# A change to a kernel

A Trainium2 kernel in raw Bass. Each change is traced through the code before it is run; then its result is given, and at the end why.

## The inputs

The reference program's inputs, by name, type and shape:

~~~text
dense_ctx: float32 [1024, 16]
ids: int32 [1024, 39]
tbl_0: float32 [125000, 16]
tbl_1: float32 [1000, 16]
tbl_2: float32 [1250, 16]
tbl_3: float32 [12500, 16]
tbl_4: float32 [1000, 16]
tbl_5: float32 [12500, 16]
tbl_6: float32 [125000, 16]
tbl_7: float32 [1000, 16]
tbl_8: float32 [125000, 16]
tbl_9: float32 [125000, 16]
tbl_10: float32 [12500, 16]
tbl_11: float32 [12500, 16]
tbl_12: float32 [1000, 16]
tbl_13: float32 [125000, 16]
tbl_14: float32 [1250, 16]
tbl_15: float32 [1250, 16]
tbl_16: float32 [12500, 16]
tbl_17: float32 [125000, 16]
tbl_18: float32 [125000, 16]
tbl_19: float32 [1250, 16]
tbl_20: float32 [1000, 16]
tbl_21: float32 [12500, 16]
tbl_22: float32 [125000, 16]
tbl_23: float32 [1250, 16]
tbl_24: float32 [12500, 16]
tbl_25: float32 [125000, 16]
tbl_26: float32 [12500, 16]
tbl_27: float32 [1000, 16]
tbl_28: float32 [1000, 16]
tbl_29: float32 [125000, 16]
tbl_30: float32 [1250, 16]
tbl_31: float32 [12500, 16]
tbl_32: float32 [125000, 16]
tbl_33: float32 [1250, 16]
tbl_34: float32 [1250, 16]
tbl_35: float32 [12500, 16]
tbl_36: float32 [1250, 16]
tbl_37: float32 [1250, 16]
tbl_38: float32 [125000, 16]
W_top1: float32 [272, 512]
b_top1: float32 [512]
W_top2: float32 [512, 256]
b_top2: float32 [256]
W_top3: float32 [256, 1]
L0_rec_W0: float32 [1521, 128]
L0_rec_W1: float32 [2496, 128]
L0_rec_W2: float32 [2496, 128]
L0_rec_b0: float32 [128]
L0_rec_b1: float32 [128]
L0_rec_b2: float32 [128]
~~~

## The kernel

This version passes the check below. Lines that stand in the diff are not repeated here, as marked.

~~~python
from contextlib import ExitStack
import concourse.bass as bass
from concourse import mybir
F32 = mybir.dt.float32
I32 = mybir.dt.int32
U32 = mybir.dt.uint32
ALU = mybir.AluOpType
ACT = mybir.ActivationFunctionType
AX = mybir.AxisListType
P = 128
B, F, D, L = 1024, 39, 16, 128
H = L // 2
NB = B // P
HD = D // 2
N = HD * P
BK = 512
NBK = N // BK
NST = 2 * NB
K = 3
SH = (F + 1) // 2
T0 = -(-SH // K)
# ... lines 22 to 40 stand in the diff
    w0_rows = nc.dram_tensor("w0_rows", [XR, F, L], F32, kind="Internal").ap()
    with ExitStack() as ctx:
        def sb(name, shape, dt=F32):
# ... lines 44 to 136 stand in the diff
            sp.dma_start(w0_cols[:, 0:F, :], w0v).then_inc(w0_copied, 16)
# ... lines 138 to 143 stand in the diff
                sp.dma_start(bias1[0:H, :], b1v[H:L, :]).then_inc(small_loaded, 16)
                sp.dma_start(bias1[H:L, :], b1v[0:H, :]).then_inc(small_loaded, 16)
                sp.dma_start(bias2[:, :], b2.rearrange("(l o) -> l o", o=1)).then_inc(small_loaded, 16)
# ... lines 147 to 323 stand in the diff
                    act.wait_ge(top_done, g + 1)
                    relu(hid1[:, m, n * BK:(n + 1) * BK], ps[g // 2][:, (g % 2) * BK:(g % 2 + 1) * BK],
                         bt1[:, m:m + 1], top_read)
                    g += 1
            for n in range(NBK):
                for m in range(M2 // P):
                    act.wait_ge(top_done, g + 1)
                    relu(hid2[:, m, n * BK:(n + 1) * BK], ps[(g % 8) // 2][:, (g % 2) * BK:(g % 2 + 1) * BK],
                         bt2[:, m:m + 1], top_read)
                    g += 1
            for n in range(NBK):
                act.wait_ge(top_done, g + 1)
                nc.scalar.activation(y[:, n * BK:(n + 1) * BK], ps[(g % 8) // 2][0:1, (g % 2) * BK:(g % 2 + 1) * BK],
                                     ACT.Copy).then_inc(top_read, 1)
# ... lines 338 to 406 stand in the diff
                        mm = nc.tensor.matmul(bank(g), w[:, m * P:(m + 1) * P], v[:, n * BK:(n + 1) * BK],
                                              start=(q == 0), stop=(q == len(parts) - 1))
                    mm.then_inc(top_done, 1)
                    g += 1
            for n in range(NBK):
                pe.wait_ge(top_read, (n + 1) * (M1 // P))
                for m in range(M2 // P):
                    if g - 8 >= (n + 1) * (M1 // P):
                        pe.wait_ge(top_read, g - 7)
                    for q in range(M1 // P):
                        mm = nc.tensor.matmul(bank(g), wt2[:, q, m * P:(m + 1) * P], hid1[:, q, n * BK:(n + 1) * BK],
                                              start=(q == 0), stop=(q == M1 // P - 1))
                    mm.then_inc(top_done, 1)
                    g += 1
            for n in range(NBK):
                pe.wait_ge(top_read, NBK * M1 // P + (n + 1) * (M2 // P))
                for q in range(M2 // P):
                    mm = nc.tensor.matmul(bank(g)[0:1, :], wt3[:, q:q + 1], hid2[:, q, n * BK:(n + 1) * BK],
                                          start=(q == 0), stop=(q == M2 // P - 1))
                mm.then_inc(top_done, 1)
                g += 1
_TBL = [f"tbl_{f}" for f in range(F)]
_INS = (["dense_ctx", "ids"] + _TBL + ["W_top1", "b_top1", "W_top2", "b_top2", "W_top3"]
        + ["L0_rec_W0", "L0_rec_W1", "L0_rec_W2", "L0_rec_b0", "L0_rec_b1", "L0_rec_b2"])
def kernel(**inputs):
    import numpy as _np
    import concourse.bacc as _bacc
    from concourse import mybir as _mybir
    from concourse.bass_utils import run_bass_kernel_spmd as _run
    nc = _bacc.Bacc("TRN2", target_bir_lowering=False, num_devices=1)
    arrays, aps = {}, {}
    for name in _INS:
        a = _np.ascontiguousarray(inputs[name])
        arrays[f"in_{name}_dram"] = a
        aps[name] = nc.dram_tensor(f"in_{name}_dram", a.shape, _mybir.dt.from_np(a.dtype), kind="ExternalInput").ap()
    out = nc.dram_tensor("out_0_dram", (B, 1), F32, kind="ExternalOutput").ap()
    args = [aps["dense_ctx"], aps["ids"], [aps[n] for n in _TBL]] + [aps[n] for n in _INS[2 + F:]]
    cin_tower(nc, *args, out)
    r = _run(nc, [arrays], core_ids=[0])
    return r.results[0]["out_0_dram"]
~~~

## The check

Each version is built for the chip and then run in the instruction-level simulator with its race detector on. The run must end, and the outputs must be finite and agree with the reference within bounds. A version can fail by a data race, a semaphore race, a deadlock, NaN or inf, wrong values, a read of memory that it has not written, or a refusal by the build. The simulator fills memory that was never written with NaN and refuses most reads of bytes that still belong to an earlier tile.

## Change 1, to the kernel above

~~~diff
--- before.py
+++ after.py
@@ -22,19 +22,59 @@
 R0 = K * F
 XR = F + T0 * K - 1
 T1 = -(-F // 2)
-RING = 5
 DN = 16
 M1, M2 = 512, 256
-HEAD = T0 + T1
+F32R = mybir.dt.float32r
+KINDS0 = "FDFFDFF"
+KINDS1 = "".join("G" if t % 2 == 0 else "D" if t % 6 == 3 else "F" for t in range(T1))
+KINDS = {0: KINDS0, 1: KINDS1, 2: KINDS1}
 ROUND = T0 + 2 * T1
 PAIR = 2 * ROUND
+HEAD = T0 + T1
+ROUND_KINDS = KINDS[0] + KINDS[2] + KINDS[1]
+HEAD_KINDS = KINDS[0] + KINDS[1]
+PAIR_KINDS = ROUND_KINDS + ROUND_KINDS
+LAST_KINDS = ROUND_KINDS + KINDS[2]
+RING = 4
+SPLIT_RING = 3
+XS_RING = 3
+LAG_SUB = 2
+LAG_READ = 3
+def kind(kinds, i):
+    return kinds[i] if i >= 0 else HEAD_KINDS[i + HEAD]
+def splits(kinds, i, which="DG"):
+    if i >= 0:
+        return sum(k in which for k in kinds[:i + 1])
+    return -sum(k in which for k in HEAD_KINDS[i + 1 + HEAD:])
+def total(which, j):
+    return sum(k in which for k in HEAD_KINDS) + j * sum(k in which for k in PAIR_KINDS)
 def slot(i):
     return i % RING if i >= 0 else (PAIR + i) % RING
+def split_slot(kinds, i):
+    n = splits(kinds, i) - 1
+    return n % SPLIT_RING if n >= 0 else (splits(PAIR_KINDS, PAIR - 1) + n) % SPLIT_RING
 def before(i):
     m = i - 1
     while slot(m) != slot(i):
         m -= 1
     return m
+def split_before(kinds, i):
+    m = i - 1
+    while m >= -HEAD and (kind(kinds, m) == "F" or split_slot(kinds, m) != split_slot(kinds, i)):
+        m -= 1
+    return m if m >= -HEAD else None
+def start(j):
+    return HEAD + PAIR * j
+def rows1(t):
+    return P if 2 * t + 1 < F else H
+def which_tile(kinds, i):
+    if i < 0:
+        i += HEAD
+        return (0, i) if i < T0 else (1, i - T0)
+    if kinds is LAST_KINDS and i >= ROUND:
+        return 2, i - ROUND
+    i %= ROUND
+    return (0, i) if i < T0 else (2, i - T0) if i < T0 + T1 else (1, i - T0 - T1)
 def cin_tower(nc, dense, ids, tables, w_top1, b_top1, w_top2, b_top2, w_top3, w0, w1, w2, b0, b1, b2, out):
     xT = nc.dram_tensor("xT", [NB, 2, XR, N], F32, kind="Internal").ap()
     w0_cols = nc.dram_tensor("w0_cols", [F, XR, L], F32, kind="Internal").ap()
@@ -44,93 +84,144 @@
             return ctx.enter_context(nc.sbuf_tensor(name, shape, dt))
         def sem(name):
             return ctx.enter_context(nc.semaphore(name))
-        ps = [ctx.enter_context(nc.psum_tensor(n, [P, N], F32)) for n in ("cur0", "cur1", "cur2", "spare")]
-        cur0, cur1, cur2, spare = ps
+        curA, curB, h1, h2 = [ctx.enter_context(nc.psum_tensor(n, [P, N], F32)) for n in ("curA", "curB", "h1", "h2")]
         ident = sb("ident", [P, P])
         idx = sb("idx", [P, F], I32)
         emb = sb("emb", [P, F * D])
-        xc = sb("xc", [F, 2, N])
+        dn = sb("dn", [P, NB, DN])
+        xc = sb("xc", [F, N])
         xk = sb("xk", [R0, N])
-        xs = sb("xs", [R0, T0, N])
+        xs = sb("xs", [R0, XS_RING, N])
         xr = sb("xr", [P, T1, N])
         z = sb("z", [P, RING, N])
-        h1 = sb("h1", [P, N])
-        h2 = sb("h2", [P, N])
+        zh = sb("zh", [P, SPLIT_RING, N], F32R)
+        zl = sb("zl", [P, SPLIT_RING, N], F32R)
         direct = sb("direct", [P, N])
         last = sb("last", [P, N])
-        w0s = sb("w0s", [P, T0, L])
-        w1s = sb("w1s", [P, T1, L])
-        w2s = sb("w2s", [P, T1, L])
+        zA = sb("zA", [P, B])
+        zB = sb("zB", [P, B])
+        sumA = sb("sumA", [P, P])
+        sumB = sb("sumB", [P, P])
         bias0 = sb("bias0", [P, 1])
         bias1 = sb("bias1", [P, 1])
         bias2 = sb("bias2", [P, 1])
-        zA = sb("zA", [P, B])
-        zB = sb("zB", [P, B])
-        zC = sb("zC", [DN, B])
-        sumA = sb("sumA", [P, P])
-        sumB = sb("sumB", [P, P])
-        w0t = z[:, 0, 0:T0 * L].rearrange("p (t l) -> p t l", t=T0)
-        dn = z[:, 1, 0:NB * DN].rearrange("p (j c) -> p j c", j=NB)
+        bt1 = sb("bt1", [P, M1 // P])
+        bt2 = sb("bt2", [P, M2 // P])
+        wt3 = sb("wt3", [P, M2 // P])
+        wf = {n: sb(f"wf{n}", [P, KINDS[n].count("F"), L]) for n in KINDS}
+        wh = {n: sb(f"wh{n}", [P, len(KINDS[n]) - KINDS[n].count("F"), L], F32R) for n in KINDS}
+        wl = {n: sb(f"wl{n}", [P, len(KINDS[n]) - KINDS[n].count("F"), L], F32R) for n in KINDS}
+        def full_at(n, t):
+            return KINDS[n][:t].count("F")
+        def split_at(n, t):
+            return t - full_at(n, t)
+        per = N // L
+        stage = {0: xr[:, 0:1, :].rearrange("p a (t l) -> p (a t) l", l=L)[:, 0:T0, :],
+                 1: xr[:, 2:2 + -(-T1 // per), :].rearrange("p a (t l) -> p (a t) l", l=L)[:, 0:T1, :],
+                 2: xr[:, 5:5 + -(-T1 // per), :].rearrange("p a (t l) -> p (a t) l", l=L)[:, 0:T1, :]}
+        w0t = xr[:, 1:2, :].rearrange("p a (t l) -> p (a t) l", l=L)[:, 0:T0, :]
+        emb1 = zB[:, 0:F * D]
         hid1 = xr[:, 0:M1 // P, :]
         hid2 = xr[:, 4:4 + M2 // P, :]
         y = xr[0:1, 6, :]
-        wA = sb("wA", [P, M1])
-        wB = sb("wB", [P, M1])
-        wC = sb("wC", [DN, M1])
-        wt2 = sb("wt2", [P, M1 // P, M2])
-        wt3 = sb("wt3", [P, M2 // P])
-        bt1 = sb("bt1", [P, M1 // P])
-        bt2 = sb("bt2", [P, M2 // P])
+        wA = xr[:, 7, 0:M1]
+        wB = xr[:, 7, M1:2 * M1]
+        wC = xr[0:DN, 8, 0:M1]
+        wt2 = xr[:, 9, :].rearrange("p (k n) -> p k n", n=M2)
+        zC = xr[0:DN, 10, :]
+        TOP_SLOTS = 11
         ident_zeroed = sem("ident_zeroed")
         ident_ready = sem("ident_ready")
         idx_loaded = sem("idx_loaded")
         gathered = sem("gathered")
+        emb_copied = sem("emb_copied")
         small_loaded = sem("small_loaded")
         weights_loaded = sem("weights_loaded")
         w0_copied = sem("w0_copied")
         w0_zeroed = sem("w0_zeroed")
         w0_loaded = sem("w0_loaded")
-        w0_ready = sem("w0_ready")
+        w0_summed = sem("w0_summed")
+        w_hi = sem("w_hi")
+        w_lo = sem("w_lo")
         transposed = sem("transposed")
         xc_copied = sem("xc_copied")
-        xT_written = sem("xT_written")
-        xs_loaded = sem("xs_loaded")
+        xT_written = [sem(f"xT_written{h}") for h in range(2)]
+        xk_loaded = sem("xk_loaded")
+        xs_loaded = [sem(f"xs_loaded{r}") for r in range(XS_RING)]
         xr_loaded = [sem(f"xr_loaded{q}") for q in range(T1 // 2)]
         z_ready = sem("z_ready")
+        hi_ready = sem("hi_ready")
+        lo_dve = sem("lo_dve")
+        lo_pool = sem("lo_pool")
         z_used = sem("z_used")
-        evac0 = sem("evac0")
-        evac1 = sem("evac1")
-        evac2 = sem("evac2")
+        read0 = sem("read0")
+        read1 = sem("read1")
+        read2 = sem("read2")
         sum_done = sem("sum_done")
         add_done = sem("add_done")
+        top_loaded = sem("top_loaded")
         dense_turned = sem("dense_turned")
         dense_copied = sem("dense_copied")
         top_done = sem("top_done")
         top_read = sem("top_read")
         out_written = sem("out_written")
         block = ctx.enter_context(nc.Block())
-        def first_tile(j):
-            return HEAD + PAIR * j
         @block.gpsimd
         def _(pool):
+            def load_ids(b):
+                pool.dma_start(idx[:, :], ids[bass.ds(b * P, P), :]).then_inc(idx_loaded, 16)
+            def gather(f, to):
+                nc.gpsimd.indirect_dma_start(
+                    out=to[:, f * D:(f + 1) * D], out_offset=None, in_=tables[f],
+                    in_offset=bass.IndirectOffsetOnAxis(ap=idx[:, f:f + 1].bitcast(U32), axis=0),
+                ).then_inc(gathered, 16)
+            def subtract(kinds, j, i):
+                if kind(kinds, i) == "G":
+                    r = rows1(which_tile(kinds, i)[1])
+                    q = split_slot(kinds, i)
+                    pool.wait_ge(hi_ready, total("DG", j) + splits(kinds, i))
+                    nc.gpsimd.tensor_tensor(zl[0:r, q, :], z[0:r, slot(i), :], zh[0:r, q, :],
+                                            ALU.subtract).then_inc(lo_pool, 1)
+            load_ids(0)
             nc.gpsimd.memset(ident[:], 1.0).then_inc(ident_zeroed, 1)
+            pool.wait_ge(idx_loaded, 16)
+            for f in range(F):
+                gather(f, emb)
             pool.wait_ge(ident_zeroed, 1)
             nc.gpsimd.affine_select(out=ident[:], in_=ident[:], compare_op=ALU.is_equal, fill=0.0, base=0,
                                     pattern=[[-1, P]], channel_multiplier=1).then_inc(ident_ready, 1)
-            def gather(j):
-                pool.dma_start(idx[:, :], ids[bass.ds(j * P, P), :]).then_inc(idx_loaded, 16)
-                pool.wait_ge(idx_loaded, 16 * (j + 1))
-                pool.nop(nofuse=True)
-                for f in range(F):
-                    nc.gpsimd.indirect_dma_start(
-                        out=emb[:, f * D:(f + 1) * D], out_offset=None, in_=tables[f],
-                        in_offset=bass.IndirectOffsetOnAxis(ap=idx[:, f:f + 1].bitcast(U32), axis=0),
-                    ).then_inc(gathered, 16)
-            gather(0)
-            with pool.Fori(1, NB) as j:
-                pool.wait_ge(gathered, 16 * F * j)
-                pool.wait_ge(transposed, 4 * j)
-                gather(j)
+            pool.wait_ge(gathered, 16 * F)
+            load_ids(1)
+            pool.wait_ge(idx_loaded, 32)
+            f = 0
+            while f < F - T1:
+                gather(f, emb1)
+                f += 1
+            for i in range(-HEAD, 0):
+                if i >= -T1:
+                    gather(f, emb1)
+                    f += 1
+                subtract(PAIR_KINDS, 0, i)
+            def turn(kinds, j, gathers):
+                f = 0
+                first, step = 22, (PAIR - 26) / F
+                for i in range(len(kinds)):
+                    subtract(kinds, j, i)
+                    if gathers and i == first:
+                        pool.wait_ge(gathered, 16 * F * (j + 2))
+                        pool.wait_ge(transposed, 4 * (j + 2))
+                        load_ids(j + 2)
+                    if gathers and i == first + 1:
+                        pool.wait_ge(idx_loaded, 16 * (j + 3))
+                        pool.nop(nofuse=True)
+                    while gathers and f < F and i >= first + 1 + f * step:
+                        gather(f, emb)
+                        f += 1
+                assert not gathers or f == F
+            with pool.Fori(0, NB - 2) as j:
+                turn(PAIR_KINDS, j, True)
+            turn(PAIR_KINDS, NB - 2, False)
+            turn(LAST_KINDS, NB - 1, False)
         @block.sync
         def _(sp):
             w0v = w0.rearrange("(f g) l -> f g l", f=F)
@@ -138,6 +229,13 @@
             sp.dma_start(w0_cols[:, F:XR, :], w0v[:, 0:XR - F, :]).then_inc(w0_copied, 16)
             sp.dma_start(w0_rows[0:F, :, :], w0v).then_inc(w0_copied, 16)
             sp.dma_start(w0_rows[F:XR, :, :], w0v[0:XR - F, :, :]).then_inc(w0_copied, 16)
+            full = P * (T1 - 1)
+            for w, n, cols in ((w1, 1, ((0, H, H), (H, 0, H))), (w2, 2, ((0, 0, L),))):
+                for to, fr, m in cols:
+                    sp.dma_start(stage[n][:, 0:T1 - 1, to:to + m],
+                                 w[0:full, fr:fr + m].rearrange("(t p) l -> p t l", p=P)).then_inc(weights_loaded, 16)
+                    sp.dma_start(stage[n][0:H, T1 - 1, to:to + m],
+                                 w[full:full + H, fr:fr + m]).then_inc(weights_loaded, 16)
             with nc.allow_non_contiguous_dma(reason="a few small columns"):
                 sp.dma_start(bias0[:, :], b0.rearrange("(l o) -> l o", o=1)).then_inc(small_loaded, 16)
                 b1v = b1.rearrange("(l o) -> l o", o=1)
@@ -147,177 +245,245 @@
                 sp.dma_start(bt1[:, :], b_top1.rearrange("(m p) -> p m", p=P)).then_inc(small_loaded, 16)
                 sp.dma_start(bt2[:, :], b_top2.rearrange("(m p) -> p m", p=P)).then_inc(small_loaded, 16)
                 sp.dma_start(wt3[:, :], w_top3.rearrange("(m p) o -> p (m o)", p=P)).then_inc(small_loaded, 16)
-                sp.dma_start(dn, dense.rearrange("(j p) c -> p j c", p=P)).then_inc(small_loaded, 16)
+                sp.dma_start(dn[:, :, :], dense.rearrange("(j p) c -> p j c", p=P)).then_inc(small_loaded, 16)
             sp.wait_ge(w0_copied, 64)
-            sp.wait_ge(w0_zeroed, 2)
+            sp.wait_ge(w0_zeroed, 1)
             for t in range(T0):
                 for k in range(K):
                     s = K * t + k
                     if s < SH:
                         cols = bass.AP(w0_cols.tensor, s * L, [[(XR + 1) * L, F], [1, L]])
-                        sp.dma_start(w0s[k:R0:K, t, :], cols).then_inc(w0_loaded, 16)
+                        sp.dma_start(stage[0][k:R0:K, t, :], cols).then_inc(w0_loaded, 16)
                     if 0 < s < SH:
                         rows = bass.AP(w0_rows.tensor, s * F * L, [[(F + 1) * L, F], [1, L]])
                         sp.dma_start(w0t[k:R0:K, t, :], rows).then_inc(w0_loaded, 16)
-            full = P * (T1 - 1)
-            for w, ws, cols in ((w1, w1s, ((0, H, H), (H, 0, H))), (w2, w2s, ((0, 0, L),))):
-                for to, fr, n in cols:
-                    sp.dma_start(ws[:, 0:T1 - 1, to:to + n],
-                                 w[0:full, fr:fr + n].rearrange("(t p) l -> p t l", p=P)).then_inc(weights_loaded, 16)
-                    sp.dma_start(ws[0:H, T1 - 1, to:to + n],
-                                 w[full:full + H, fr:fr + n]).then_inc(weights_loaded, 16)
-            def load_xs(j, half):
+            def load_xk(b, half):
                 for k in range(K):
-                    src = bass.AP(xT.tensor, (2 * j + half) * XR * N + k * N, [[N, F], [K * N, T0], [1, N]])
-                    sp.dma_start(xs[k:R0:K, :, :], src).then_inc(xs_loaded, 16)
-                    src = bass.AP(xT.tensor, (2 * j + half) * XR * N, [[N, F], [1, N]])
-                    sp.dma_start(xk[k:R0:K, :], src).then_inc(xs_loaded, 16)
-            def load_xr(q, j, half):
+                    src = bass.AP(xT.tensor, (2 * b + half) * XR * N, [[N, F], [1, N]])
+                    sp.dma_start(xk[k:R0:K, :], src).then_inc(xk_loaded, 16)
+            def load_xs(t, b, half):
+                for k in range(K):
+                    src = bass.AP(xT.tensor, ((2 * b + half) * XR + K * t + k) * N, [[N, F], [1, N]])
+                    sp.dma_start(xs[k:R0:K, t % XS_RING, :], src).then_inc(xs_loaded[t % XS_RING], 16)
+            def load_xr(q, b, half):
                 for par in range(2):
                     n = 2 if 4 * q + 2 + par < F else 1
-                    src = bass.AP(xT.tensor, (2 * j + half) * XR * N + (4 * q + par) * N,
-                                  [[0, H], [2 * N, n], [1, N]])
+                    src = bass.AP(xT.tensor, ((2 * b + half) * XR + 4 * q + par) * N, [[0, H], [2 * N, n], [1, N]])
                     sp.dma_start(xr[par * H:par * H + H, 2 * q:2 * q + n, :], src).then_inc(xr_loaded[q], 16)
-            def round_loads(s, base, j_next, half_next):
-                sp.wait_ge(xT_written, 32 * (j_next + 1))
-                sp.wait_ge(z_ready, base - T1)
-                load_xs(j_next, half_next)
+            def first_xs(b, half):
+                load_xk(b, half)
+                for t in range(XS_RING):
+                    load_xs(t, b, half)
+            def round_loads(s, j, i, b, half, b2, half2):
+                for t in range(XS_RING, T0):
+                    sp.wait_ge(z_ready, start(j) + i + t - XS_RING + 1)
+                    load_xs(t, b, half)
                 for q in range(T1 // 2):
-                    sp.wait_ge(z_ready, base + T0 + 2 * q + 2)
-                    load_xr(q, j_next, half_next)
-            sp.wait_ge(xT_written, 32)
-            load_xs(0, 0)
-            for q in range(T1 // 2):
+                    sp.wait_ge(z_ready, start(j) + i + T0 + 2 * q + 2)
+                    load_xr(q, b, half)
+                if b2 is not None:
+                    sp.wait_ge(xT_written[half2], 32 * (b2 + 1))
+                    first_xs(b2, half2)
+            sp.wait_ge(xT_written[0], 32)
+            first_xs(0, 0)
+            sp.wait_ge(w_lo, sum(len(k) - k.count("F") for k in KINDS.values()))
+            sp.wait_ge(w_hi, sum(len(k) for k in KINDS.values()))
+            for t in range(XS_RING, T0):
+                sp.wait_ge(z_ready, t - XS_RING + 1)
+                load_xs(t, 0, 0)
+                load_xr(t - XS_RING, 0, 0)
+            for q in range(T0 - XS_RING, T1 // 2):
                 load_xr(q, 0, 0)
-            sp.dma_start(wA[0:H, :], w_top1[H:2 * H, :]).then_inc(small_loaded, 16)
-            sp.dma_start(wA[H:P, :], w_top1[0:H, :]).then_inc(small_loaded, 16)
-            sp.dma_start(wB[:, :], w_top1[P:2 * P, :]).then_inc(small_loaded, 16)
-            sp.dma_start(wC[:, :], w_top1[2 * P:2 * P + DN, :]).then_inc(small_loaded, 16)
-            sp.dma_start(wt2[:, :, :], w_top2.rearrange("(k p) n -> p k n", p=P)).then_inc(small_loaded, 16)
+            sp.wait_ge(z_ready, T0)
+            sp.wait_ge(xT_written[1], 32)
+            first_xs(0, 1)
             with sp.Fori(0, NB - 1) as j:
-                round_loads(2 * j, first_tile(j), j, 1)
-                round_loads(2 * j + 1, first_tile(j) + ROUND, j + 1, 0)
-            round_loads(NST - 2, first_tile(NB - 1), NB - 1, 1)
+                round_loads(2 * j, j, 0, j, 1, j + 1, 0)
+                round_loads(2 * j + 1, j, ROUND, j + 1, 0, j + 1, 1)
+            round_loads(NST - 2, NB - 1, 0, NB - 1, 1, None, None)
+            sp.wait_ge(z_ready, start(NB - 1) + ROUND + TOP_SLOTS)
+            sp.dma_start(wA[0:H, :], w_top1[H:2 * H, :]).then_inc(top_loaded, 16)
+            sp.dma_start(wA[H:P, :], w_top1[0:H, :]).then_inc(top_loaded, 16)
+            sp.dma_start(wB[:, :], w_top1[P:2 * P, :]).then_inc(top_loaded, 16)
+            sp.dma_start(wC[:, :], w_top1[2 * P:2 * P + DN, :]).then_inc(top_loaded, 16)
+            sp.dma_start(wt2[:, :, :], w_top2.rearrange("(k p) n -> p k n", p=P)).then_inc(top_loaded, 16)
             sp.wait_ge(top_read, 14)
             sp.dma_start(out.rearrange("b o -> o b"), y).then_inc(out_written, 16)
             sp.wait_ge(out_written, 16)
         @block.vector
         def _(dve):
-            nc.vector.memset(w0s[:], 0.0).then_inc(w0_zeroed, 1)
-            nc.vector.memset(w0t, 0.0).then_inc(w0_zeroed, 1)
+            nc.vector.memset(xr[:, 0:2, :], 0.0).then_inc(w0_zeroed, 1)
+            def weight_lo(n, t, m):
+                dve.wait_ge(w_hi, m + 1)
+                dst, q = wl[n], split_at(n, t)
+                nc.vector.tensor_tensor(dst[:, q, :], stage[n][:, t, :], wh[n][:, q, :], ALU.subtract).then_inc(w_lo, 1)
             dve.wait_ge(w0_loaded, 16 * (2 * SH - 1))
-            nc.vector.tensor_tensor(w0s[:], w0s[:], w0t, ALU.add).then_inc(w0_ready, 1)
-            def product(base, i, a, b, rows):
-                dve.wait_ge(z_used, base + before(i) + 1)
-                nc.vector.tensor_tensor(z[0:rows, slot(i), :], a, b, ALU.mult).then_inc(z_ready, 1)
-            def layer0(base, i, s, half):
-                dve.wait_ge(xs_loaded, 32 * K * (s + 1))
-                for t in range(T0):
-                    product(base, i + t, xk[:, :], xs[:, t, :], R0)
-            def layer12(base, i, s, h):
-                for t in range(T1):
-                    if t % 2 == 0:
+            nc.vector.tensor_tensor(stage[0], stage[0], w0t, ALU.add).then_inc(w0_summed, 1)
+            m = 0
+            for n in (1, 2, 0):
+                for t in range(len(KINDS[n])):
+                    if KINDS[n][t] != "F":
+                        weight_lo(n, t, m)
+                    m += 1
+            def product(kinds, j, i, s):
+                n, t = which_tile(kinds, i)
+                m = before(i)
+                if m >= -HEAD and kind(kinds, m) == "G":
+                    dve.wait_ge(lo_pool, total("G", j) + splits(kinds, m, "G"))
+                if m >= -HEAD and kind(kinds, m) == "D":
+                    dve.wait_ge(lo_dve, total("D", j) + splits(kinds, m, "D"))
+                if m >= -HEAD and kind(kinds, m) == "F":
+                    dve.wait_ge(z_used, start(j) + m + 1)
+                if n == 0:
+                    if t == 0:
+                        dve.wait_ge(xk_loaded, 16 * K * (s + 1))
+                    r, loads = t % XS_RING, len(range(t % XS_RING, T0, XS_RING))
+                    dve.wait_ge(xs_loaded[r], 16 * K * (loads * s + t // XS_RING + 1))
+                    nc.vector.tensor_tensor(z[0:R0, slot(i), :], xk[:, :], xs[:, r, :], ALU.mult).then_inc(z_ready, 1)
+                else:
+                    if t == 0 and n == 1:
+                        dve.wait_ge(read0, 3 * (s + 1))
+                    if t == 0 and n == 2:
+                        dve.wait_ge(read1, 3 * (s + 1))
+                    if t % 2 == 0 and n == 1:
                         dve.wait_ge(xr_loaded[t // 2], 32 * (s + 1))
-                    rows = P if 2 * t + 1 < F else H
-                    product(base, i + t, xr[0:rows, t, :], h[0:rows, :], rows)
-            def sum_d(src, s, half, j, which, total, part):
-                dst = total[:, bass.ds(j * P, P)]
+                    r, h = rows1(t), h1 if n == 1 else h2
+                    nc.vector.tensor_tensor(z[0:r, slot(i), :], xr[0:r, t, :], h[0:r, :], ALU.mult).then_inc(z_ready, 1)
+            def subtract(kinds, j, i):
+                if i >= -HEAD and kind(kinds, i) == "D":
+                    n, t = which_tile(kinds, i)
+                    r = R0 if n == 0 else rows1(t)
+                    q = split_slot(kinds, i)
+                    dve.wait_ge(hi_ready, total("DG", j) + splits(kinds, i))
+                    nc.vector.tensor_tensor(zl[0:r, q, :], z[0:r, slot(i), :], zh[0:r, q, :],
+                                            ALU.subtract).then_inc(lo_dve, 1)
+            def sum_d(src, s, half, b, which, total_, part):
+                dst = total_[:, bass.ds(b * P, P)]
                 nc.vector.tensor_reduce(part[:] if half else dst, src[:].rearrange("p (d b) -> p b d", d=HD),
                                         AX.X, ALU.add).then_inc(sum_done, 1)
                 if half:
                     dve.wait_ge(sum_done, 2 * s + 1 + which)
                     nc.vector.tensor_tensor(dst, dst, part[:], ALU.add).then_inc(add_done, 1)
-            def round_(s, base, i, j, half):
-                layer0(base, i, s + 1, 1 - half)
-                dve.wait_ge(evac1, 3 * (s + 1))
-                sum_d(direct, s, half, j, 0, zA, sumA)
-                layer12(base, i + T0, s, h2)
-                dve.wait_ge(evac0, 3 * (s + 2))
-                for t in range(T1):
-                    if t == 8:
-                        dve.wait_ge(evac2, s + 1)
-                        sum_d(last, s, half, j, 1, zB, sumB)
-                    if t % 2 == 0:
-                        dve.wait_ge(xr_loaded[t // 2], 32 * (s + 2))
-                    rows = P if 2 * t + 1 < F else H
-                    product(base, i + T0 + T1 + t, xr[0:rows, t, :], h1[0:rows, :], rows)
-            dve.wait_ge(dense_turned, 1)
-            dve.wait_ge(w0_ready, 1)
-            dve.wait_ge(xs_loaded, 32 * K)
-            for t in range(HEAD):
-                if t == T0:
-                    dve.wait_ge(evac0, 3)
-                if t >= RING:
-                    dve.wait_ge(z_used, HEAD + before(t - HEAD) + 1)
-                if t < T0:
-                    nc.vector.tensor_tensor(z[0:R0, slot(t - HEAD), :], xk[:, :], xs[:, t, :],
-                                            ALU.mult).then_inc(z_ready, 1)
-                else:
-                    u = t - T0
-                    if u % 2 == 0:
-                        dve.wait_ge(xr_loaded[u // 2], 32)
-                    rows = P if 2 * u + 1 < F else H
-                    nc.vector.tensor_tensor(z[0:rows, slot(t - HEAD), :], xr[0:rows, u, :], h1[0:rows, :],
-                                            ALU.mult).then_inc(z_ready, 1)
+            def round_(kinds, s, j, i0, b, half):
+                for u in range(ROUND):
+                    i = i0 + u
+                    if u == T0:
+                        dve.wait_ge(read1, 3 * (s + 1))
+                        sum_d(direct, s, half, b, 0, zA, sumA)
+                    if u == T0 + T1 + 8:
+                        dve.wait_ge(read2, s + 1)
+                        sum_d(last, s, half, b, 1, zB, sumB)
+                    product(kinds, j, i, s if T0 <= u < T0 + T1 else s + 1)
+                    subtract(kinds, j, i - LAG_SUB)
+            for i in range(-HEAD, 0):
+                product(PAIR_KINDS, 0, i, 0)
+                subtract(PAIR_KINDS, 0, i - LAG_SUB)
             with dve.Fori(0, NB - 1) as j:
-                round_(2 * j, first_tile(j), 0, j, 0)
-                round_(2 * j + 1, first_tile(j), ROUND, j, 1)
-            base = first_tile(NB - 1)
-            round_(NST - 2, base, 0, NB - 1, 0)
-            dve.wait_ge(evac1, 3 * NST)
+                round_(PAIR_KINDS, 2 * j, j, 0, j, 0)
+                round_(PAIR_KINDS, 2 * j + 1, j, ROUND, j, 1)
+            round_(LAST_KINDS, NST - 2, NB - 1, 0, NB - 1, 0)
+            for i in range(ROUND, ROUND + T1 + LAG_SUB):
+                if i < ROUND + T1:
+                    product(LAST_KINDS, NB - 1, i, NST - 1)
+                subtract(LAST_KINDS, NB - 1, i - LAG_SUB)
+            dve.wait_ge(read1, 3 * NST)
             sum_d(direct, NST - 1, 1, NB - 1, 0, zA, sumA)
-            layer12(base, ROUND, NST - 1, h2)
-            dve.wait_ge(evac2, NST)
+            dve.wait_ge(read2, NST)
             sum_d(last, NST - 1, 1, NB - 1, 1, zB, sumB)
         @block.scalar
         def _(act):
-            def copy_xc(j):
-                if j is not 0:
-                    act.wait_ge(xT_written, 32 * j)
-                for r in range(4):
-                    act.wait_ge(transposed, 4 * j + r + 1)
-                    nc.scalar.activation(xc[:, r // 2, (r % 2) * BK:(r % 2 + 1) * BK],
-                                         spare[0:F, (r % 2) * BK:(r % 2 + 1) * BK], ACT.Copy).then_inc(xc_copied, 1)
-                act.wait_ge(xc_copied, 4 * (j + 1))
-                to = [xT[bass.ds(j, 1), :, 0:F, :], xT[bass.ds(j, 1), :, F:XR, :]]
-                act.dma_start(to[0].rearrange("o h f c -> (o f) h c"), xc[:, :, :]).then_inc(xT_written, 16)
-                act.dma_start(to[1].rearrange("o h f c -> (o f) h c"),
-                              xc[0:XR - F, :, :]).then_inc(xT_written, 16)
+            def weight_hi(n, t):
+                if KINDS[n][t] == "F":
+                    dst = wf[n][:, full_at(n, t), :]
+                else:
+                    dst = wh[n][:, split_at(n, t), :]
+                r = P if n == 0 else rows1(t)
+                nc.scalar.activation(dst[0:r, :], stage[n][0:r, t, :], ACT.Copy).then_inc(w_hi, 1)
+            act.wait_ge(weights_loaded, 16 * 6)
+            for n in (1, 2, 0):
+                if n == 0:
+                    act.wait_ge(w0_summed, 1)
+                for t in range(len(KINDS[n])):
+                    weight_hi(n, t)
+            def hi(kinds, j, i):
+                if kind(kinds, i) != "F":
+                    n, t = which_tile(kinds, i)
+                    r = R0 if n == 0 else rows1(t)
+                    act.wait_ge(z_ready, start(j) + i + 1)
+                    m = split_before(kinds, i)
+                    if m is not None:
+                        act.wait_ge(z_used, start(j) + m + 1)
+                    nc.scalar.activation(zh[0:r, split_slot(kinds, i), :], z[0:r, slot(i), :],
+                                         ACT.Copy).then_inc(hi_ready, 1)
+            def copy_xc(b, half, cur):
+                if half == 1:
+                    act.wait_ge(xT_written[0], 32 * (b + 1))
+                elif b is not 0:
+                    act.wait_ge(xT_written[1], 32 * b)
+                for r in range(2):
+                    act.wait_ge(transposed, 4 * b + 2 * half + r + 1)
+                    nc.scalar.activation(xc[:, r * BK:(r + 1) * BK], cur[0:F, r * BK:(r + 1) * BK],
+                                         ACT.Copy).then_inc(xc_copied, 1)
+                act.wait_ge(xc_copied, 4 * b + 2 * half + 2)
+                to = xT[bass.ds(b, 1), half, :, :].rearrange("o f c -> (o f) c")
+                act.dma_start(to[0:F, :], xc[:, :]).then_inc(xT_written[half], 16)
+                act.dma_start(to[F:XR, :], xc[0:XR - F, :]).then_inc(xT_written[half], 16)
             def relu(dst, src, bias, done):
                 nc.scalar.activation(dst, src, ACT.Relu, bias=bias).then_inc(done, 1)
-            def read0(s, base_done):
-                act.wait_ge(z_used, base_done)
-                relu(h1[0:H, :], cur0[0:H, :], bias0[0:H, :], evac0)
-                relu(h1[H:P, :], cur0[0:H, :], bias0[0:H, :], evac0)
+            def take0(s, cur):
+                relu(h1[0:H, :], cur[0:H, :], bias0[0:H, :], read0)
+                relu(h1[H:P, :], cur[0:H, :], bias0[0:H, :], read0)
                 if s is not 0:
                     act.wait_ge(sum_done, 2 * s - 1)
-                relu(direct[H:P, :], cur0[H:P, :], bias0[H:P, :], evac0)
-            def read1(base_done):
-                act.wait_ge(z_used, base_done)
-                relu(h2[0:H, :], cur1[H:P, :], bias1[H:P, :], evac1)
-                relu(h2[H:P, :], cur1[H:P, :], bias1[H:P, :], evac1)
-                relu(direct[0:H, :], cur1[0:H, :], bias1[0:H, :], evac1)
-            def read2(base_done):
-                act.wait_ge(z_used, base_done)
-                relu(last[:, :], cur2[:, :], bias2[:, :], evac2)
-            act.wait_ge(dense_turned, 1)
-            nc.scalar.activation(zC[:, :], spare[0:DN, :], ACT.Copy).then_inc(dense_copied, 1)
-            copy_xc(0)
+                relu(direct[H:P, :], cur[H:P, :], bias0[H:P, :], read0)
+            def take1(cur):
+                relu(h2[0:H, :], cur[H:P, :], bias1[H:P, :], read1)
+                relu(h2[H:P, :], cur[H:P, :], bias1[H:P, :], read1)
+                relu(direct[0:H, :], cur[0:H, :], bias1[0:H, :], read1)
+            def take2(cur):
+                relu(last[:, :], cur[:, :], bias2[:, :], read2)
+            copy_xc(0, 0, curA)
+            copy_xc(0, 1, curB)
             act.wait_ge(small_loaded, 16 * 8)
-            read0(0, T0)
-            read1(HEAD)
-            def round_(s, base, copy_next):
-                read0(s + 1, base + T0)
-                if copy_next is not None:
-                    copy_xc(copy_next)
-                read2(base + T0 + T1)
-                read1(base + ROUND)
+            for i in range(-HEAD, 0):
+                hi(PAIR_KINDS, 0, i)
+                if i == -T1 - 1 + LAG_READ:
+                    act.wait_ge(z_used, T0)
+                    take0(0, curA)
+            act.wait_ge(gathered, 2 * 16 * F)
+            act.wait_ge(transposed, 4)
+            nc.scalar.activation(emb[:, :], emb1, ACT.Copy).then_inc(emb_copied, 1)
+            def round_(kinds, s, j, i0, cur, other, b_next):
+                for u in range(ROUND):
+                    i = i0 + u
+                    hi(kinds, j, i)
+                    if u == LAG_READ - 1:
+                        act.wait_ge(z_used, start(j) + i0)
+                        take1(other)
+                    if u == T0 - 1 + LAG_READ:
+                        act.wait_ge(z_used, start(j) + i0 + T0)
+                        take0(s + 1, cur)
+                    if b_next is not None and u in (T0 + 7, T0 + 13):
+                        copy_xc(b_next, int(u == T0 + 13), cur)
+                    if u == T0 + T1 - 1 + LAG_READ:
+                        act.wait_ge(z_used, start(j) + i0 + T0 + T1)
+                        take2(other)
             with act.Fori(0, NB - 1) as j:
-                round_(2 * j, first_tile(j), j + 1)
-                round_(2 * j + 1, first_tile(j) + ROUND, None)
-            round_(NST - 2, first_tile(NB - 1), None)
-            read2(first_tile(NB - 1) + ROUND + T1)
-            act.wait_ge(small_loaded, 16 * 13)
+                round_(PAIR_KINDS, 2 * j, j, 0, curA, curB, j + 1)
+                round_(PAIR_KINDS, 2 * j + 1, j, ROUND, curB, curA, None)
+            j = NB - 1
+            round_(LAST_KINDS, NST - 2, j, 0, curA, curB, None)
+            for i in range(ROUND, ROUND + T1):
+                hi(LAST_KINDS, j, i)
+                if i == ROUND - 1 + LAG_READ:
+                    act.wait_ge(z_used, start(j) + ROUND)
+                    take1(curA)
+                if i == ROUND + 16:
+                    act.wait_ge(dense_turned, 1)
+                    nc.scalar.activation(zC, h1[0:DN, :], ACT.Copy).then_inc(dense_copied, 1)
+            act.wait_ge(z_used, start(j) + ROUND + T1)
+            take2(curB)
+            ps = (h1, curA, h2, curB)
             g = 0
             for n in range(NBK):
                 for m in range(M1 // P):
@@ -338,69 +504,93 @@
                 g += 1
         @block.tensor
         def _(pe):
-            def transposes(j):
-                pe.wait_ge(gathered, 16 * F * (j + 1))
-                pe.nop(nofuse=True)
+            def transposes(half, cur):
                 ev = emb[:, :].rearrange("p (f d) -> p f d", d=D)
-                for r in range(4):
-                    if r >= 2:
-                        pe.wait_ge(xc_copied, 4 * j + r - 1)
+                for r in range(2):
+                    for c in range(4):
+                        mm = nc.tensor.transpose(cur[0:F, r * BK + c * P:r * BK + (c + 1) * P],
+                                                 ev[:, :, HD * half + 4 * r + c], ident[:, :])
+                    mm.then_inc(transposed, 1)
+            def contract(kinds, j, i, cur, tiles):
+                n, t = which_tile(kinds, i)
+                r = R0 if n == 0 else rows1(t)
+                first, stop = t == 0, t == tiles - 1
+                def passes(w, v, start_, stop_):
+                    for b in range(NBK):
+                        mm = nc.tensor.matmul(cur[:, b * BK:(b + 1) * BK], w[0:r, :], v[0:r, b * BK:(b + 1) * BK],
+                                              start=start_, stop=stop_)
+                    return mm
+                if kind(kinds, i) == "F":
+                    pe.wait_ge(z_ready, start(j) + i + 1)
+                    mm = passes(wf[n][:, full_at(n, t), :], z[:, slot(i), :], first, stop)
+                else:
+                    q, w = split_slot(kinds, i), split_at(n, t)
+                    pe.wait_ge(hi_ready, total("DG", j) + splits(kinds, i))
+                    passes(wl[n][:, w, :], zh[:, q, :], first, False)
+                    passes(wh[n][:, w, :], zh[:, q, :], False, False)
+                    lo = lo_dve if kind(kinds, i) == "D" else lo_pool
+                    pe.wait_ge(lo, total(kind(kinds, i), j) + splits(kinds, i, kind(kinds, i)))
+                    mm = passes(wh[n][:, w, :], zl[:, q, :], False, stop)
+                mm.then_inc(z_used, 1)
+            pe.wait_ge(ident_ready, 1)
+            pe.wait_ge(gathered, 16 * F)
+            transposes(0, curA)
+            transposes(1, curB)
+            pe.wait_ge(w_hi, sum(len(k) for k in KINDS.values()))
+            pe.wait_ge(w_lo, sum(len(k) - k.count("F") for k in KINDS.values()))
+            pe.wait_ge(xc_copied, 4)
+            for i in range(-HEAD, 0):
+                if i < -T1:
+                    contract(PAIR_KINDS, 0, i, curA, T0)
+                else:
+                    contract(PAIR_KINDS, 0, i, curB, T1)
+            def round_(kinds, s, j, i0, cur, other, b_next):
+                if s is not 0:
+                    pe.wait_ge(read2, s)
+                for u in range(T0):
+                    contract(kinds, j, i0 + u, cur, T0)
+                pe.wait_ge(read1, 3 * (s + 1))
+                for u in range(T0, T0 + T1):
+                    contract(kinds, j, i0 + u, other, T1)
+                    if b_next is not None and u == T0 + 4:
+                        pe.wait_ge(read0, 3 * (s + 2))
+                        pe.wait_ge(emb_copied, 1)
+                        pe.wait_ge(gathered, 16 * F * (b_next + 1))
                         pe.nop(nofuse=True)
-                    for c in range(4):
-                        d = 4 * r + c
-                        src = ev[:, :, d]
-                        mm = nc.tensor.transpose(spare[0:F, (r % 2) * BK + c * P:(r % 2) * BK + (c + 1) * P],
-                                                 src, ident[:, :])
-                    mm.then_inc(transposed, 1)
-            def contract(cur, w, base, i, tiles, rows_of):
-                for t in range(tiles):
-                    pe.wait_ge(z_ready, base + i + t + 1)
-                    r = rows_of(t)
-                    for b in range(NBK):
-                        mm = nc.tensor.matmul(cur[:, b * BK:(b + 1) * BK], w[0:r, t, :],
-                                              z[0:r, slot(i + t), b * BK:(b + 1) * BK],
-                                              start=(t == 0), stop=(t == tiles - 1))
-                    mm.then_inc(z_used, 1)
-            def rows0(t):
-                return R0
-            def rows12(t):
-                return P if 2 * t + 1 < F else H
-            pe.wait_ge(ident_ready, 1)
-            pe.wait_ge(small_loaded, 16 * 8)
-            for c in range(NB):
-                mm = nc.tensor.transpose(spare[0:DN, c * P:(c + 1) * P], dn[:, c, :], ident[:, :])
-            mm.then_inc(dense_turned, 1)
-            pe.wait_ge(dense_copied, 1)
-            transposes(0)
-            pe.wait_ge(w0_ready, 1)
-            contract(cur0, w0s, HEAD, -HEAD, T0, rows0)
-            pe.wait_ge(weights_loaded, 16 * 6)
-            contract(cur1, w1s, HEAD, -T1, T1, rows12)
-            def round_(s, base, i, copy_next):
-                pe.wait_ge(evac0, 3 * (s + 1))
-                contract(cur0, w0s, base, i, T0, rows0)
-                if copy_next is not None:
-                    transposes(copy_next)
-                if s is not 0:
-                    pe.wait_ge(evac2, s)
-                contract(cur2, w2s, base, i + T0, T1, rows12)
-                pe.wait_ge(evac1, 3 * (s + 1))
-                contract(cur1, w1s, base, i + T0 + T1, T1, rows12)
+                        transposes(0, cur)
+                    if b_next is not None and u == T0 + 10:
+                        pe.wait_ge(xc_copied, 4 * b_next + 2)
+                        pe.nop(nofuse=True)
+                        transposes(1, cur)
+                pe.wait_ge(read0, 3 * (s + 2))
+                if b_next is not None:
+                    pe.wait_ge(xc_copied, 4 * b_next + 4)
+                for u in range(T0 + T1, ROUND):
+                    contract(kinds, j, i0 + u, cur, T1)
             with pe.Fori(0, NB - 1) as j:
-                round_(2 * j, first_tile(j), 0, j + 1)
-                round_(2 * j + 1, first_tile(j), ROUND, None)
-            round_(NST - 2, first_tile(NB - 1), 0, None)
-            pe.wait_ge(evac2, NST - 1)
-            contract(cur2, w2s, first_tile(NB - 1), ROUND, T1, rows12)
-            pe.wait_ge(small_loaded, 16 * 13)
-            pe.wait_ge(evac0, 3 * NST)
-            pe.wait_ge(evac1, 3 * NST)
-            pe.wait_ge(evac2, NST)
-            pe.wait_ge(add_done, 2 * NB)
-            g = 0
+                round_(PAIR_KINDS, 2 * j, j, 0, curA, curB, j + 1)
+                round_(PAIR_KINDS, 2 * j + 1, j, ROUND, curB, curA, None)
+            j = NB - 1
+            round_(LAST_KINDS, NST - 2, j, 0, curA, curB, None)
+            pe.wait_ge(read2, NST - 1)
+            for i in range(ROUND, ROUND + T1):
+                contract(LAST_KINDS, j, i, curB, T1)
+                if i == ROUND + 13:
+                    for c in range(NB):
+                        mm = nc.tensor.transpose(h1[0:DN, c * P:(c + 1) * P], dn[:, c, :], ident[:, :])
+                    mm.then_inc(dense_turned, 1)
+            ps = (h1, curA, h2, curB)
             def bank(g):
                 return ps[(g % 8) // 2][:, (g % 2) * BK:(g % 2 + 1) * BK]
+            pe.wait_ge(top_loaded, 16 * 5)
+            pe.wait_ge(dense_copied, 1)
+            pe.wait_ge(read1, 3 * NST)
+            pe.wait_ge(add_done, 2 * NB - 2)
+            g = 0
             for n in range(NBK):
+                if n == 1:
+                    pe.wait_ge(read2, NST)
+                    pe.wait_ge(add_done, 2 * NB)
                 for m in range(M1 // P):
                     parts = ((wA, zA), (wB, zB), (wC, zC))
                     for q, (w, v) in enumerate(parts):
~~~

### Trace

1. The diff, in order.
   - Constants: RING 5→4, KINDS strings (F full, D/G split), SPLIT_RING 3, XS_RING 3, LAG_SUB 2, LAG_READ 3, plus slot, split and total helpers.
   - Buffers: PSUM becomes curA, curB, h1, h2. SBUF gains zh, zl, wf, wh, wl, and xs becomes a ring. Weight staging and the top weights wA, wB, wC and wt2 now live in xr, and emb1 in zB.
   - Semaphores: read0/1/2, hi_ready, lo_dve, lo_pool, w_hi, w_lo, per-slot xs_loaded, per-half xT_written, emb_copied, top_loaded.
   - gpsimd: interleaves gathers with G subtractions.
   - sync: staged weight loads, ring loads, late top loads.
   - vector: weight lows, products, D subtractions, sums.
   - scalar: weight highs, `hi`, copy_xc, take0/1/2.
   - tensor: transposes into cur, three-pass contractions, a dense turn into h1.

2. Numbers. T0=7, T1=20, HEAD=27, ROUND=47, PAIR=94. KINDS1 has G at even t (10), D at t=3, 9, 15, and F at the other 7. KINDS0 has D at t=1 and t=4. Head tiles run from i=-27: layer 0 is -27..-21 and layer 1 is -20..-1. start(0)=27.

3. SBUF space per partition: xr 80 KiB, z 16, zh 12, zl 12, xs 12, xk and xc 8, direct/last/zA/zB 16, wf 9.5, wh 14, wl 14, and ident, emb, dn, idx, sums and small columns about 5. The total is about 198.5 KiB, under the roughly 208 KiB that the Trainium skill's SBUF page gives as usable. PSUM is 4 tiles of 4 KiB, exactly 16 KiB. Space fits.

4. Weight staging. Could the lows read unwritten rows? `weight_lo` reads 128 partitions of wh. Only t=19 has 64 rows and its kind is F, so it has no low part. For n=0 the memset of `xr[:, 0:2, :]` covers rows 117..127 and s=20. w0_loaded expects 39 increments of 16, from 20 columns and 19 rows. w_hi reaches 47 and w_lo 28, and sync waits for both before `load_xr` overwrites the stage. Closed.

5. z ring at the pair seam. slot(0)=0 and slot(-2)=92%4=0, so product(0) reuses the slot of tile -2. Would DVE wait there for a subtraction it issues later? Tile -2 is t=18, G, done by gpsimd under `lo_pool`. Tile -1 is t=19, F, under z_used. No self-wait at the seam.

6. Split ring. A pair has 56 splits. The first split of a pair (n=0, slot 0) follows n=-2, tile -4. `hi` waits for z_used of that tile, and PE increments z_used only after its zl pass, so both zh and zl are free. Closed by `act.wait_ge(z_used, start(j) + m + 1)`.

7. Startup. Sync loads xk and xs after `xT_written[0]` reaches 32. copy_xc(0, 1) waits for that value before rewriting xc. PE fills curA and curB by transposes and contracts after `xc_copied` 4. Transposed bank 0 is read while bank 1 is being written, which are different banks. Nothing unordered shows.

8. First layer 0 tiles. DVE does products -27..-21, raising z_ready to 7. ACT does hi(-26) and hi(-23), both D. PE contracts and z_used reaches 7. Slot reuse, for example product(-23) after -27 (F), is met by PE's z_used 1. DVE also subtracts -26 after product(-24). This part proceeds.

9. Next tile, i=-20: which_tile gives (1, 0). DVE meets `if t == 0 and n == 1: dve.wait_ge(read0, 3 * (s + 1))` with s=0, so it needs read0 ≥ 3. The only increments of read0 are the three relus in `take0`. Where does ACT issue them?

10. ACT head loop: `for i in range(-HEAD, 0): hi(PAIR_KINDS, 0, i)` and then `if i == -T1 - 1 + LAG_READ:`. That index is -20-1+3 = -18. So hi(-20), hi(-19) and hi(-18) precede take0(0, curA).

11. Is hi(-20) empty? kind(-20) = HEAD_KINDS[7] = KINDS1[0] = "G", so it is not. It executes `act.wait_ge(z_ready, start(j) + i + 1)`, which is 27-20+1 = 8. z_ready stands at 7 and its eighth increment is product(-20).

12. Can anything else break the circle? z_ready is incremented only by `product`, on DVE, in order. read0 is incremented only on ACT, behind hi(-20). DVE waits for read0=3 before product(-20), while ACT waits for z_ready=8 before take0. PE then stands at hi_ready for tile -20, and gpsimd in its subtract for -20. Sync can finish its waits up to z_ready 7, but increments neither semaphore. The cycle is closed on every schedule.

13. Do the ordinary rounds have the same shape? take0 is at u=9 with layer 1 products at u=27, and take1 is at u=2 with layer 2 products at u=7. Those gaps exceed the lag. The tail does repeat the fault: the final layer 2 starts at i=47 (t=0, G) needing `read1` 3·NST, while `take1(curA)` comes after hi(49). hi(47) needs product(47).

14. Remaining places. Before the gathers rewrite emb, gpsimd waits for transposed 4(j+2), and PE's turn comes after emb_copied. PE transposes at u=11 after read0 and at u=17 after xc_copied 4b+2, while ACT copies at u=14 and u=20, which is consistent. The last gather has f=38 and falls at i=90 < 94. zC in xr slot 10 is written at i=63, past product t=10, and the top loads wait for z_ready start+58. These hold.

15. Weighing: the head cycle of steps 9 to 12 is certain and comes within the first 8 products. No race or unwritten read was found on the way to it, and no operand is clearly illegal. The forecast is that DVE and ACT wait on each other for ever at tile -20.

Verdict before the run: it deadlocks (chance of passing: 2 in 100).

### Result

The version deadlocked.

~~~text
DeadlockException: Deadlock detected!
simulate(): machine quiescent with 42 timeline(s) still parked — deadlock:
  core 0 I-1614: parked on SemWait { wait: SyncWait { sync_type: semaphore, id: 136, ant_name: Some("read0"), wait_mode: sem_ge_imm, wait_value: Some(3), wait_reg: None }, receive_overhead_ns: 11 }
  core 0 I-238: parked on SemWait { wait: SyncWait { sync_type: semaphore, id: 132, ant_name: Some("hi_ready"), wait_mode: sem_ge_imm, wait_value: Some(3), wait_reg: None }, receive_overhead_ns: 35 }
  core 0 I-2511: parked on SemWait { wait: SyncWait { sync_type: semaphore, id: 131, ant_name: Some("z_ready"), wait_mode: sem_ge_imm, wait_value: Some(8), wait_reg: None }, receive_overhead_ns: 8 }
  core 0 I-3173: parked on SemWait { wait: SyncWait { sync_type: semaphore, id: 132, ant_name: Some("hi_ready"), wait_mode: sem_ge_imm, wait_value: Some(3), wait_reg: None }, receive_overhead_ns: 29 }
[cut]
~~~

## Trying a fix

Steps 9 to 12 found it: the vector wait for `read0` 3 is product(-20)'s, the scalar wait for `z_ready` 8 is hi(-20)'s, and both waits for `hi_ready` 3 follow from it. Step 13's tail twin needs the same cure: read before the dependent layer's first `hi`.

~~~diff
--- before.py
+++ after.py
@@ -448,5 +448,5 @@
             for i in range(-HEAD, 0):
                 hi(PAIR_KINDS, 0, i)
-                if i == -T1 - 1 + LAG_READ:
+                if i == -T1 - 1:
                     act.wait_ge(z_used, T0)
                     take0(0, curA)
@@ -474,9 +474,8 @@
             j = NB - 1
             round_(LAST_KINDS, NST - 2, j, 0, curA, curB, None)
+            act.wait_ge(z_used, start(j) + ROUND)
+            take1(curA)
             for i in range(ROUND, ROUND + T1):
                 hi(LAST_KINDS, j, i)
-                if i == ROUND - 1 + LAG_READ:
-                    act.wait_ge(z_used, start(j) + ROUND)
-                    take1(curA)
                 if i == ROUND + 16:
                     act.wait_ge(dense_turned, 1)
~~~

`take0` now needs only the seven layer 0 tiles; the low part of tile -23 follows product(-21), so `z_used` reaches 7 before product(-20). In the tail every D tile of layer 1 is subtracted by product(44), so `take1` can finish before product(47). Counts and buffers stay the same. The remaining risk is a race or a numeric fault behind the early deadlock, in code that has not yet run. Chance of passing: 80 in 100.

The patched version passed the check.

The run confirms that both waits are met and that the check finds no further fault in the patched version; the patched version was not run on a chip. The patch cures the fault by reordering. It gives up the read lag at the head and in the tail, where `take0` and `take1(curA)` no longer follow the next layer's first `hi` calls, while rounds keep theirs. The tail hunk was not tested alone.

## Why change 1 failed

Each engine runs its stream in order, so a read that the next layer's products need must stand before any wait of the same engine for those products; the rule comes from the code. Before the change ACT had no per-tile `hi`: `read0(0, T0)` and `read1(HEAD)` waited only for finished contractions. A chip would hang too (not run); the Trainium skill's page on debugging hangs lists unsatisfiable semaphore waits as a cause.

The trace in hindsight. The forecast of the deadlock was right, by the right cause; steps 9 to 12 decided it, and they hold. Step 13 named a second fault in the final layer 2, which no run reached. The patched version does not have it, since `take1(curA)` now stands before the loop. That version keeps the rest of the change, so its pass settles the doubts on space, staging, ring reuse and the gathers for the check only.

To carry over. When an engine's reads of a finished accumulator are delayed by a lag inside a loop that also serves later tiles, check whether one of those later tiles already depends on the delayed read, at the head, in a middle round and at the tail separately.
